# A change to a kernel

A Trainium2 kernel in raw Bass. Each change is traced through the code before it is run; then its result is given, and at the end why.

## The inputs

From the reference program:

~~~python
kernel_name = 'mk_adaln_ffn_d1_seqx_r4_6548fc'
_drawn_inputs = setup_inputs
def setup_inputs(seed: int=0):
    np.random.seed(seed)
    _w = jnp.asarray
    def _rec_inputs():
        import jax
        import jax.numpy as jnp
        _rk = jax.random.key(seed)
        x = -0.000125 + 0.9999 * jax.random.normal(jax.random.fold_in(_rk, 1), (2, 1024, 256), jnp.float32)
        _lenS = 1024 - jax.random.randint(jax.random.fold_in(_rk, 7), (2,), 0, max(1, 1024 // 4) + 1, jnp.int32)
        _lenS2 = 1024 - jax.random.randint(jax.random.fold_in(_rk, 8), (2,), 0, max(1, 1024 // 4) + 1, jnp.int32)
        cond_512 = 0.00782532 + 1.00527 * jax.random.normal(jax.random.fold_in(_rk, 11), (2, 128), jnp.float32)
        return (x, cond_512)
    x, cond_512 = _rec_inputs()
    def _L0_cond_setup():
        import jax, jax.numpy as jnp
        import numpy as np
        IN_DIM = 256
        OUT_DIM = 256
        MU_DIM = 128
        K = 30
        key = jax.random.key(seed)
        k1, k2, k3, k4, k5 = jax.random.split(key, 5)
        B, S = (16, 512)
        x = jax.random.normal(k1, (B, S, IN_DIM), dtype=jnp.float32)
        mu = jax.random.normal(k2, (B, MU_DIM), dtype=jnp.float32)
        W_dec = jax.random.normal(k3, (MU_DIM, (IN_DIM + 1) * K), dtype=jnp.float32) / np.sqrt(MU_DIM)
        b_dec = jax.random.normal(k4, ((IN_DIM + 1) * K,), dtype=jnp.float32) * 0.01
        V = jax.random.normal(k5, (K, OUT_DIM), dtype=jnp.float32) / np.sqrt(K)
        return {'x': x, 'mu': mu, 'W_dec': W_dec, 'b_dec': b_dec, 'V': V}
    _L0_cond_all = _L0_cond_setup()
    _L0_cond_in = {k: v for k, v in _L0_cond_all.items() if k in ('W_dec', 'b_dec', 'V')}
    del _L0_cond_all
    def _L0_ffn_setup():
        import jax, jax.numpy as jnp
        import numpy as np
        E = 8
        K = 2
        D = 256
        H = 256
        B, T = (2, 256)
        key = jax.random.key(seed)
        ks = jax.random.split(key, 6)
        s = 0.02
        return {'x': jax.random.normal(ks[0], (B, T, D), dtype=jnp.float32), 'gate_w': jax.random.normal(ks[1], (E, D), dtype=jnp.float32) * s, 'lb_bias': jnp.zeros((E,), dtype=jnp.float32), 'w1': jax.random.normal(ks[2], (E, H, D), dtype=jnp.float32) * s, 'w2': jax.random.normal(ks[3], (E, D, H), dtype=jnp.float32) * s, 'cfc': jax.random.normal(ks[4], (H, D), dtype=jnp.float32) * s, 'cproj': jax.random.normal(ks[5], (D, H), dtype=jnp.float32) * s}
    _L0_ffn_all = _L0_ffn_setup()
    _L0_ffn_in = {k: v for k, v in _L0_ffn_all.items() if k in ('gate_w', 'lb_bias', 'w1', 'w2', 'cfc', 'cproj')}
    del _L0_ffn_all
    return {'x': x, 'cond_512': cond_512, 'L0_cond_W_dec': _L0_cond_in['W_dec'], 'L0_cond_b_dec': _L0_cond_in['b_dec'], 'L0_cond_V': _L0_cond_in['V'], 'L0_ffn_gate_w': _L0_ffn_in['gate_w'], 'L0_ffn_lb_bias': _L0_ffn_in['lb_bias'], 'L0_ffn_w1': _L0_ffn_in['w1'], 'L0_ffn_w2': _L0_ffn_in['w2'], 'L0_ffn_cfc': _L0_ffn_in['cfc'], 'L0_ffn_cproj': _L0_ffn_in['cproj']}
def setup_inputs(seed=0):
    import zlib
    import numpy as np
    out = dict(_drawn_inputs(seed))
    spreads = {'L0_ffn_lb_bias': (0.0, 0.294)}
    factors = {'L0_cond_b_dec': 2.934}
    for name, (base, spread) in spreads.items():
        noise = np.random.default_rng([zlib.crc32(name.encode()), seed]).standard_normal(out[name].shape)
        drawn = base * np.exp(spread * noise) if base else spread * noise
        out[name] = jnp.asarray(drawn.astype(out[name].dtype))
    for name, factor in factors.items():
        out[name] = (out[name] * factor).astype(out[name].dtype)
    return out
~~~

## The kernel

This version passes the check below. Parts that the changes do not touch are left out, as marked.

~~~python
from contextlib import ExitStack
import concourse.bass as bass
from concourse import mybir
F32 = mybir.dt.float32
F32R = mybir.dt.float32r
F16 = mybir.dt.float16
I32 = mybir.dt.int32
ALU = mybir.AluOpType
ACT = mybir.ActivationFunctionType
X_AXIS = mybir.AxisListType.X
P = 128
BATCH, SEQ, D = 2, 1024, 256
N = BATCH * SEQ
E, H = 8, 256
MU, RANK = 128, 30
KD = D // P
CH = 512
NC = N // CH
CT = CH // P
G = 2
GN = N // G
GJ = GN // P
GC = NC // G
GT = (2 * GN + E * (P - 1)) // P
NT = G * GT
NQ = NT // 2
RING = 3
LANE = 32
WK = 4
WG = -(-RANK // WK)
MUZ = 2 * LANE - 1
ORING = 4
EW = KD * H + KD * D
BIG = 3.0e38
_WIDTHS = [("gate", KD * E), ("lb", E), ("rank_score", E), ("token", GJ), ("tile_no", GT),
           ("b_dec", D + 1), ("ident", P), ("V", BATCH * D)]
COL, _at = {}, 0
for _name, _width in _WIDTHS:
    COL[_name] = (_at, _at + _width)
    _at += _width
PACK = _at
F16_TRI, F16_ONES, F16_IOTA, F16_TILE, F16_PACK = 0, P, 2 * P, 3 * P, 3 * P + GT + GT % 2
def build_moe(nc, mu, small, small16, wdec, xT, xrows, experts, out):
    rows_dram = [nc.dram_tensor(f"cond_rows{g}", (GN, D), F32, kind="Internal").ap() for g in range(G)]
    y_dram = [nc.dram_tensor(f"expert_rows{g}", ((GT + 1) * P, D), F32, kind="Internal").ap() for g in range(G)]
    rows_v = [a.rearrange("(n t p) d -> n p t d", t=2, p=P) for a in rows_dram]
    y_v = [a.rearrange("(n t p) d -> n p t d", t=2, p=P) for a in y_dram]
    xrows_v = xrows.rearrange("(j p) d -> p j d", p=P)
    with ExitStack() as ctx:
        def sb(name, shape, dt=F32):
            return ctx.enter_context(nc.sbuf_tensor(name, shape, dt))
        def sem(name):
            return ctx.enter_context(nc.semaphore(name))
# ... lines 54 to 63 left out
        ut_sb = sb("ut_sb", [P, D + 1])
        bias = sb("bias", [P, KD, BATCH])
        scratch = sb("scratch", [P, ORING * 2 * D])
        orow = scratch[:, :].rearrange("p (s t d) -> p s t d", s=ORING, t=2)
        relu = scratch[:, 0:2 * H]
        hid = scratch[:, 2 * H:4 * H]
        xs_hl = sb("xs_hl", [P, 2, 2, KD, P], F32R)
        ht_hl = sb("ht_hl", [P, 2, 2, KD, P], F32R)
        sh_hl = sb("sh_hl", [P, 2, KD, CH], F32R)
        lg = sb("logits", [P, G, GJ, E])
        biased = sb("biased", [P, 2, GJ, E])
        best = sb("best", [P, 2, GJ])
        score = sb("score", [P, GJ, E])
        top_score = sb("top_score", [P, GJ])
        sel = sb("sel", [P, G, 2, GJ, E])
# ... lines 79 to 95 left out
        slot_i = sb("slot_i", [P, G, 2, GJ], I32)
# ... lines 97 to 99 left out
        acc = wreg[:, 0:N // P * D].rearrange("p (j d) -> p j d", d=D)
# ... lines 101 to 104 left out
        STAGE = (at + RING * 2 * D - N // P * D) // EW
# ... lines 106 to 109 left out
        def fin(g, j, c):
            if g == 0:
                return fin_xo[:, (2 * j + c) * D:(2 * j + c + 1) * D]
            if j < fin_fit:
                return wreg[:, fin_at + (2 * j + c) * D:fin_at + (2 * j + c + 1) * D]
            return orow[:, ORING - 2 + j - fin_fit, c, :]
        def col(name, rows=P):
            return pack[0:rows, COL[name][0]:COL[name][1]]
# ... lines 118 to 122 left out
        bank = [ctx.enter_context(nc.psum_tensor(f"bank{i}", [P, 512], F32)) for i in range(8)]
        route_ps = bank[0:2]
        pair_ps = bank[2:4]
        cond_ps = bank[4:8]
        x_ps, z_ps, ht_ps, y_ps = bank[4:8]
        out_ps = bank[6:8]
        small_loaded = sem("small_loaded")
        mu_loaded = sem("mu_loaded")
        wdec_loaded = [sem(f"wdec_loaded{i}") for i in range(WG)]
        x_loaded = [sem(f"x_loaded{c}") for c in range(NC)]
        stage_loaded = [sem(f"stage_loaded{i}") for i in range(STAGE)]
        xrows_loaded = sem("xrows_loaded")
        rows_written = [[sem(f"rows_written{g}{r}") for r in range(ORING)] for g in range(G)]
        gathered = [sem(f"gathered{r}") for r in range(RING)]
        y_written = [sem(f"y_written{r}") for r in range(RING)]
        edge_written = sem("edge_written")
        fin_loaded = [sem(f"fin_loaded{j}") for j in range(GJ)]
        out_written = sem("out_written")
        decoded = sem("decoded")
        param_done = sem("param_done")
        cond_done = sem("cond_done")
        logits_done = sem("logits_done")
        rows_done = sem("rows_done")
        counts_done = sem("counts_done")
        token_done = sem("token_done")
        sh1_done = sem("sh1_done")
        sh2_done = sem("sh2_done")
        xt_done = sem("xt_done")
        z_done = sem("z_done")
        htr_done = sem("htr_done")
        yps_done = sem("yps_done")
# ... lines 154 to 160 left out
        sh_hi = sem("sh_hi")
# ... lines 162 to 170 left out
        o_ready = sem("o_ready")
        o_lo = sem("o_lo")
# ... lines 173 to 177 left out
        squared = sem("squared")
        sh_lo = sem("sh_lo")
        xs_lo = sem("xs_lo")
        ht_lo = sem("ht_lo")
        acc_ready = sem("acc_ready")
        half_ready = sem("half_ready")
        out_ready = sem("out_ready")
        x_lo_pool = sem("x_lo_pool")
        w_lo = sem("w_lo")
        DVE_X = 3
        GAP = 1
        LAST = NQ - 1
        COUNTS_AT, TOKENS_AT = 1, 6
        HEAD = 2 + 2 * RING
        LOOPS = (NQ - HEAD - 1) // RING
        TAIL = range(HEAD + RING * LOOPS, NQ)
        BOUNDARY = (GT - 1) // 2
        assert GT % 2 == 1 and 0 < LOOPS and NT % 2 == 0 and GJ * 2 * 256 == NC * KD * CH
        def for_pairs(engine, body):
            for q in range(HEAD):
                body(q, q % RING, q // RING)
            with engine.Fori(0, LOOPS) as i:
                for q0 in range(HEAD, HEAD + RING):
                    body(RING * i + q0, q0 % RING, i + q0 // RING)
            for q in TAIL:
                body(q, q % RING, q // RING)
        def is_first(q):
            return isinstance(q, int) and q == 0
# ... lines 206 to 209 left out
        def _(sp):
            sp.dma_start(mu_sb[:, :], mu).then_inc(mu_loaded, 16)
            for n in range(WG):
                g = WG - 1 - n
                lo, hi = g * WK * (D + 1), min((g + 1) * WK, RANK) * (D + 1)
                sp.dma_start(wreg[:, lo:hi], wdec[:, lo:hi]).then_inc(wdec_loaded[n], 16)
                if n == 3:
                    sp.dma_start(pack[:, :], small).then_inc(small_loaded, 16)
                    sp.dma_start(pack16[:, :], small16).then_inc(small_loaded, 16)
            for c in range(NC):
                sp.dma_start(xo[:, c, :, :], xT[c]).then_inc(x_loaded[c], 16)
            for n in range(E + 1):
                if n < STAGE:
                    first = (N // P * D + (STAGE - 1 - n) * EW) // (WK * (D + 1))
                    sp.wait_ge(decoded, WG - first)
                else:
                    sp.wait_ge(w_hi, n - STAGE + 1)
                    sp.wait_ge(w_lo, n - STAGE + 1)
                e = (n + E) % (E + 1)
                sp.dma_start(stage[n % STAGE], experts[e]).then_inc(stage_loaded[n % STAGE], 16)
                if n == STAGE + 2:
                    sp.wait_ge(decoded, WG)
                    sp.dma_start(acc, xrows_v).then_inc(xrows_loaded, 16)
            def write_y(g, q, r, n, written=None):
                sp.wait_ge(y_copied, n)
                sp.dma_start(y_v[g][bass.ds(q - g * BOUNDARY, 1)].rearrange("a p t d -> p (a t) d"),
                             y_sb[:, r, :, :]).then_inc(y_written[r] if written is None else written, 16)
            def write_all(g, first, end):
                loops = (end - first) // RING
                with sp.Fori(0, loops) as i:
                    for u in range(RING):
                        write_y(g, RING * i + (first + u), (first + u) % RING, RING * i + (first + u + 1))
                for q in range(first + RING * loops, end):
                    write_y(g, q, q % RING, q + 1)
            write_all(0, 0, BOUNDARY)
            write_y(1, BOUNDARY, BOUNDARY % RING, BOUNDARY + 1, edge_written)
            sp.wait_ge(edge_written, 16)
            write_y(0, BOUNDARY, BOUNDARY % RING, BOUNDARY + 1)
            write_all(1, BOUNDARY + 1, NQ)
            for g in range(G):
                for j in range(GJ):
                    sp.wait_ge(out_ready, g * GJ + j + 1)
                    t0 = (g * GJ + j) * P
                    sp.dma_start(out[t0:t0 + P, :], fin(g, j, 1)).then_inc(out_written, 16)
            sp.wait_ge(out_written, 16 * G * GJ)
        @block.gpsimd
        def _(pool):
            for c in range(DVE_X, NC):
                pool.wait_ge(x_hi, c + 1)
                nc.gpsimd.tensor_tensor(xo_lo[:, c, :, :], xo[:, c, :, :], xo_hi[:, c, :, :].bitcast(F32),
                                        ALU.subtract).then_inc(x_lo_pool, 1)
            for n in range(E + 1):
                e = (n + E) % (E + 1)
                pool.wait_ge(w_hi, n + 1)
                nc.gpsimd.tensor_tensor(w_hl[:, e, 1, :], stage[n % STAGE], w_hl[:, e, 0, :].bitcast(F32),
                                        ALU.subtract).then_inc(w_lo, 1)
            def writes(r, pairs):
                return 16 * len(range(r, pairs, RING))
            def gather_y(g, j):
                for c in range(2):
                    nc.gpsimd.indirect_dma_start(
                        out=fin(g, j, c), out_offset=None, in_=y_dram[g],
                        in_offset=bass.IndirectOffsetOnAxis(ap=slot_i[:, g, c, j:j + 1], axis=0),
                    ).then_inc(fin_loaded[j], 16)
            pending = [(0, j) for j in range(GJ)]
            for q in range(NQ):
                for t in range(2):
                    s = 2 * q + t
                    g = s // GT
                    if s == 0:
                        pool.wait_ge(w_lo, E + 1)
                    if s % GT == 0:
                        pool.wait_ge(token_ready, g + 1)
                        for r in range(ORING):
                            pool.wait_ge(rows_written[g][r], 16 * (GJ // (2 * ORING)))
                    if t == 0 and q >= RING:
                        pool.wait_ge(xt_done, q - RING + 1)
                    nc.gpsimd.indirect_dma_start(
                        out=xs[:, q % RING, t, :], out_offset=None, in_=rows_dram[g],
                        in_offset=bass.IndirectOffsetOnAxis(ap=token_of[:, s:s + 1], axis=0),
                    ).then_inc(gathered[q % RING], 16)
                if q >= BOUNDARY + 6 and pending:
                    if pending[0] == (0, 0):
                        for r in range(RING):
                            pool.wait_ge(y_written[r], writes(r, BOUNDARY + 1))
                        pool.wait_ge(token_done, G)
                        pool.wait_ge(rows_done, G * GJ // 2)
                        pool.wait_ge(o_lo, NC)
                    for _ in range(2):
                        if pending:
                            gather_y(*pending.pop(0))
            while pending:
                gather_y(*pending.pop(0))
            for r in range(RING):
                pool.wait_ge(y_written[r], writes(r, NQ))
            for j in range(GJ):
                gather_y(1, j)
        @block.tensor
        def _(pe):
            mm = nc.tensor.matmul
            def split_product(dst, terms):
                last = None
                for n, ((s_hi, s_lo), (m_hi, m_lo)) in enumerate(terms):
                    mm(dst, s_hi, m_hi, start=(n == 0), stop=False)
                    mm(dst, s_hi, m_lo, start=False, stop=False)
                    last = mm(dst, s_lo, m_hi, start=False, stop=(n == len(terms) - 1))
                return last
# ... lines 317 to 342 left out
            def cond(c):
                b = c * CH // SEQ
                pe.wait_ge(x_hi, c + 1)
                if c < DVE_X:
                    pe.wait_ge(x_lo, c + 1)
                else:
                    pe.wait_ge(x_lo_pool, c + 1 - DVE_X)
                pe.wait_ge(cw_hi, b + 1)
                pe.wait_ge(cw_lo, b + 1)
                for m in range(KD):
                    n = KD * c + m
                    if n == 3:
                        pe.wait_ge(bias_ready, 1)
                    if n >= 4:
                        pe.wait_ge(o_ready, n - 3)
                    terms = [((cw_hl[:, b, 0, k * D + m * P:k * D + (m + 1) * P],
                               cw_hl[:, b, 1, k * D + m * P:k * D + (m + 1) * P]),
                              (xo_hi[:, c, k, :], xo_lo[:, c, k, :])) for k in range(KD)]
                    split_product(cond_ps[n % 4][:, :], terms).then_inc(cond_done, 1)
            def logits(c):
                g = c // GC
                pe.wait_ge(gate_hi, 1)
                pe.wait_ge(gate_lo, 1)
                pe.wait_ge(o_lo, c + 1)
                for t in range(CT):
                    j = c % GC * CT + t
                    n = 0
                    for k in range(KD):
                        for part in (xo_hi, xo_lo):
                            last = mm(route_ps[g][:, j * 2 * E:(j + 1) * 2 * E],
                                      part[:, c, k, t * P:(t + 1) * P],
                                      gate_hl[:, k, :, :].rearrange("p e s -> p (e s)"),
                                      start=(n == 0), stop=(n == 2 * KD - 1))
                            n += 1
                last.then_inc(logits_done, 1)
            def rows(g):
                for n in range(g * GJ // 2, (g + 1) * GJ // 2):
                    if n < 2:
                        pe.wait_ge(cw_lo, n + 1)
                    else:
                        pe.wait_ge(rows_copied, n - 1)
                    for t in range(2):
                        c, tt = (2 * n + t) // CT, (2 * n + t) % CT
                        for k in range(KD):
                            last = nc.tensor.transpose(pair_ps[n % 2][:, t * D + k * P:t * D + (k + 1) * P],
                                                       xo[:, c, k, tt * P:(tt + 1) * P], ident)
                    last.then_inc(rows_done, 1)
            def counts(g):
                pe.wait_ge(mask_ready, g + 1)
# ... lines 392 to 401 left out
            def tokens(g):
                for n in range(2 * GJ):
                    pe.wait_ge(onehot_ready, g * (2 * GJ + 1) + n + 2)
                    last = mm(route_ps[g][:, 0:GT], oh_lane[:, n, :], oh_token[:, n, :],
                              start=(n == 0), stop=(n == 2 * GJ - 1))
                last.then_inc(token_done, 1)
            def w_part(e, part, layer, k, m=None):
                lo = layer * KD * H + k * D
                return w_hl[:, e, part, lo:lo + D] if m is None else w_hl[:, e, part, lo + m * P:lo + (m + 1) * P]
            def shared_first(c):
                if c == 0:
                    pe.wait_ge(w_hi, 1)
                    pe.wait_ge(w_lo, 1)
                pe.wait_ge(o_lo, c + 1)
                for m in range(KD):
                    n = KD * c + m
                    if n < 2:
                        pe.wait_ge(rows_copied, G * GJ // 2)
                    else:
                        pe.wait_ge(squared, (n - 1) if n < KD * GAP + 2 else (n - 1) + NQ)
                    terms = [((w_part(E, 0, 0, k, m), w_part(E, 1, 0, k, m)),
                              (xo_hi[:, c, k, :], xo_lo[:, c, k, :])) for k in range(KD)]
                    split_product(pair_ps[n % 2][:, :], terms).then_inc(sh1_done, 1)
            def shared_second(c):
                pe.wait_ge(sh_hi, KD * (c + 1))
                pe.wait_ge(sh_lo, KD * (c + 1))
                for v in range(2):
                    n = 2 * c + v
                    if n < 2:
                        pe.wait_ge(o_ready, KD * NC)
                    elif n in (2 * GAP, 2 * GAP + 1):
                        pe.wait_ge(ht_lo, NQ)
                        pe.wait_ge(y_copied, NQ)
                    else:
                        pe.wait_ge(acc_ready, n - 1)
                    for t in range(2):
                        at_ = (2 * v + t) * P
                        terms = [((sh_hl[:, 0, k, at_:at_ + P], sh_hl[:, 1, k, at_:at_ + P]),
                                  (w_part(E, 0, 1, k), w_part(E, 1, 1, k))) for k in range(KD)]
                        last = split_product(out_ps[n % 2][:, t * D:(t + 1) * D], terms)
                    last.then_inc(sh2_done, 1)
            cond(0)
            cond(1)
            cond(2)
            logits(0)
            cond(3)
            logits(1)
            rows(0)
            counts(0)
            rows(1)
            shared_first(0)
            tokens(0)
            shared_second(0)
            logits(2)
            logits(3)
            def dyn_w(e, part, layer, k):
                lo = layer * KD * H + k * D
                return w_hl[:, bass.ds(e, 1), part, lo:lo + D]
            def transpose_x(r, n_gathered):
                pe.wait_ge(gathered[r], 32 * n_gathered)
                for t in range(2):
                    for k in range(KD):
                        last = nc.tensor.transpose(x_ps[:, (t * KD + k) * P:(t * KD + k + 1) * P],
                                                   xs[:, r, t, k * P:(k + 1) * P], ident)
                last.then_inc(xt_done, 1)
            def first_layer(experts_, q):
                pe.wait_ge(xs_lo, q + 1)
                pe.wait_ge(squared, KD * GAP + q)
                for t in range(2):
                    terms = [((xs_hl[:, 0, t, k, :], xs_hl[:, 1, t, k, :]),
# ... lines 472 to 474 left out
            def second_layer(experts_, q):
                pe.wait_ge(ht_lo, q + 1)
                if not is_first(q):
                    pe.wait_ge(y_copied, q)
                for t in range(2):
                    terms = [((ht_hl[:, 0, t, k, :], ht_hl[:, 1, t, k, :]),
                              (dyn_w(experts_[t], 0, 1, k), dyn_w(experts_[t], 1, 1, k))) for k in range(KD)]
                    last = split_product(y_ps[:, t * D:(t + 1) * D], terms)
                last.then_inc(yps_done, 1)
            def transpose_h(q):
                pe.wait_ge(squared, KD * GAP + q + 1)
                for t in range(2):
                    for k in range(KD):
                        last = nc.tensor.transpose(ht_ps[:, (t * KD + k) * P:(t * KD + k + 1) * P],
                                                   hid[:, t * H + k * P:t * H + (k + 1) * P], ident)
                last.then_inc(htr_done, 1)
            pe.wait_ge(w_lo, E + 1)
            pe.wait_ge(o_ready, KD * NC)
            pe.wait_ge(acc_ready, 2 * GAP)
            transpose_x(0, 1)
            def load_experts(first, pairs):
                regs = owner_regs[0:2 * pairs]
                pe.reg_load(regs, owner[0:1, bass.ds(2 * first, 2 * pairs)])
                values = [pe.snap(r, min_val=0, max_val=E - 1) for r in regs]
                return [values[2 * n:2 * n + 2] for n in range(pairs)]
            def tile_pair(q, slot, turn, now, before):
                first_layer(now, q)
                if not is_last(q):
                    transpose_x((slot + 1) % RING, turn + (slot + 1) // RING + 1)
                if not is_first(q):
                    second_layer(before, q - 1)
                transpose_h(q)
# ... lines 507 to 517 left out
                    q0 = HEAD + u
                    tile_pair(RING * i + q0, q0 % RING, i + q0 // RING, experts_of[u + 1], experts_of[u])
            experts_of = load_experts(TAIL[0] - 1, len(TAIL) + 1)
            for u, q in enumerate(TAIL):
                tile_pair(q, q % RING, q // RING, experts_of[u + 1], experts_of[u])
            second_layer(experts_of[-1], LAST)
            for c in range(GAP, NC):
                shared_first(c)
                shared_second(c)
        @block.scalar
        def _(act):
            copy = nc.scalar.activation
            def split_x(c):
                act.wait_ge(x_loaded[c], 16)
                copy(xo_hi[:, c, :, :], xo[:, c, :, :], ACT.Copy).then_inc(x_hi, 1)
            def split_w(n):
                e = (n + E) % (E + 1)
                act.wait_ge(stage_loaded[n % STAGE], 16 * (n // STAGE + 1))
                copy(w_hl[:, e, 0, :], stage[n % STAGE], ACT.Copy).then_inc(w_hi, 1)
            def split_o(c):
                act.wait_ge(o_ready, KD * (c + 1))
                copy(xo_hi[:, c, :, :], xo[:, c, :, :], ACT.Copy).then_inc(o_hi, 1)
            def copy_rows(n):
                g = 2 * n // GJ
                act.wait_ge(rows_done, n + 1)
                if n >= ORING:
                    act.wait_ge(rows_written[(n - ORING) // (GJ // 2)][n % ORING], 16)
                copy(orow[:, n % ORING, :, :], pair_ps[n % 2][:, :].rearrange("p (t d) -> p t d", d=D),
                     ACT.Copy).then_inc(rows_copied, 1)
                act.wait_ge(rows_copied, n + 1)
                act.dma_start(rows_v[g][n % (GJ // 2)], orow[:, n % ORING, :, :])\
                    .then_inc(rows_written[g][n % ORING], 16)
            def relu_unit(ps, produced, n_produced, n_squared):
                act.wait_ge(produced, n_produced)
                if n_squared is not None:
                    act.wait_ge(squared, n_squared)
                copy(relu[:, :], ps[:, :], ACT.Relu).then_inc(relu_done, 1)
            def split_shared(c, m, n):
                act.wait_ge(squared, n + 1)
                if c >= 1:
                    act.wait_ge(sh2_done, 2 * c)
                copy(sh_hl[:, 0, m, :], hid[:, :], ACT.Copy).then_inc(sh_hi, 1)
            act.wait_ge(small_loaded, 32)
            copy(gate_hl[:, :, :, 0], col("gate").rearrange("p (k e) -> p k e", e=E), ACT.Copy).then_inc(gate_hi, 1)
            for c in range(2):
                split_x(c)
            for b in range(BATCH):
                act.wait_ge(param_done, b + 1)
                copy(cw_hl[:, b, 0, :], pair_ps[b][:, :], ACT.Copy).then_inc(cw_hi, 1)
            for c in range(2, NC):
                split_x(c)
            split_w(0)
            split_w(1)
            split_o(0)
            split_o(1)
            split_w(2)
            split_w(3)
            split_o(2)
            for n in range(GJ // 2):
                copy_rows(n)
            split_w(4)
            split_w(5)
            split_o(3)
            for n in range(GJ // 2, GJ):
                copy_rows(n)
            split_w(6)
            act.wait_ge(lg_ready, 1)
            copy(gate_s[:, 0, :], lg[:, 0, :, :].rearrange("p j e -> p (j e)"), ACT.Sigmoid).then_inc(sigmoid_done, 1)
            split_w(7)
            split_w(8)
            for r in range(ORING):
                act.wait_ge(rows_written[1][r], 16 * (GJ // (2 * ORING)))
            for c in range(GAP):
                for m in range(KD):
                    n = KD * c + m
                    relu_unit(pair_ps[n % 2], sh1_done, n + 1, n if n else None)
                    split_shared(c, m, n)
            def split_xs(q):
                act.wait_ge(xt_done, q + 1)
                if not is_first(q):
                    act.wait_ge(z_done, q)
                copy(xs_hl[:, 0, :, :, :].rearrange("p t k n -> p (t k n)"), x_ps[:, :], ACT.Copy).then_inc(xs_hi, 1)
            def split_ht(q):
                act.wait_ge(htr_done, q + 1)
                if not is_first(q):
                    act.wait_ge(yps_done, q)
                copy(ht_hl[:, 0, :, :, :].rearrange("p t k n -> p (t k n)"), ht_ps[:, :], ACT.Copy).then_inc(ht_hi, 1)
            def copy_y(q, slot, turn):
                act.wait_ge(yps_done, q + 1)
                if not isinstance(turn, int) or turn > 0:
                    act.wait_ge(y_written[slot], 16 * turn)
                copy(y_sb[:, slot, :, :].rearrange("p t d -> p (t d)"), y_ps[:, :], ACT.Copy).then_inc(y_copied, 1)
            UNITS = KD * GAP
            def tile_pair(q, slot, turn):
                relu_unit(z_ps, z_done, q + 1, q + UNITS)
                if not is_last(q):
                    split_xs(q + 1)
                if not is_first(q):
                    copy_y(q - 1, (slot - 1) % RING, turn if slot else turn - 1)
                split_ht(q)
                if isinstance(q, int) and q == 2:
                    act.wait_ge(lg_ready, 2)
                    copy(gate_s[:, 1, :], lg[:, 1, :, :].rearrange("p j e -> p (j e)"),
                         ACT.Sigmoid).then_inc(sigmoid_done, 1)
            split_xs(0)
            for_pairs(act, tile_pair)
            copy_y(LAST, LAST % RING, LAST // RING)
            for c in range(GAP, NC):
                for m in range(KD):
                    n = KD * c + m
                    relu_unit(pair_ps[n % 2], sh1_done, n + 1, n + NQ)
                    split_shared(c, m, n + NQ)
        @block.vector
        def _(dve):
            tt, ts, stt, red = (nc.vector.tensor_tensor, nc.vector.tensor_scalar,
                                nc.vector.scalar_tensor_tensor, nc.vector.tensor_reduce)
            steps = [0]
            def step(ins):
                ins.then_inc(route_step, 1)
                steps[0] += 1
                dve.wait_ge(route_step, steps[0])
            def split_x(c):
                dve.wait_ge(x_hi, c + 1)
                tt(xo_lo[:, c, :, :], xo[:, c, :, :], xo_hi[:, c, :, :].bitcast(F32), ALU.subtract).then_inc(x_lo, 1)
            def add_bias(c):
                b = c * CH // SEQ
# ... lines 644 to 647 left out
            def split_o(c):
                dve.wait_ge(o_hi, c + 1)
                tt(xo_lo[:, c, :, :], xo[:, c, :, :], xo_hi[:, c, :, :].bitcast(F32), ALU.subtract).then_inc(o_lo, 1)
# ... lines 651 to 694 left out
            def one_hot_tiles(g):
                if g:
                    dve.wait_ge(token_done, g)
                step(tt(oh_tile[:, :, :], iota_tile.unsqueeze(1).to_broadcast([P, 2 * GJ, GT]),
                        tile_f[:, :, :].rearrange("p c j -> p (c j)").unsqueeze(2).to_broadcast([P, 2 * GJ, GT]),
                        ALU.is_equal))
                token = col("token")
                tt(oh_token[:, :, :].rearrange("p (c j) n -> p c j n", c=2),
                   oh_tile[:, :, :].rearrange("p (c j) n -> p c j n", c=2),
                   token.unsqueeze(1).unsqueeze(3).to_broadcast([P, 2, GJ, GT]), ALU.mult).then_inc(onehot_ready, 1)
            def one_hot_lanes(first, end):
                for n in range(first, end):
                    ts(oh_lane[:, n, :], iota_lane, lane_f[:, n // GJ, n % GJ:n % GJ + 1], None,
                       ALU.is_equal).then_inc(onehot_ready, 1)
            def owners(g):
                step(tt(owner_cmp[:, :, :],
                        pack[0:1, COL["tile_no"][0]:COL["tile_no"][1]].unsqueeze(2).to_broadcast([1, GT, E]),
                        scan[0:1, 3, 4:].unsqueeze(1).to_broadcast([1, GT, E]), ALU.is_ge))
                step(red(owner_f[:, :], owner_cmp[:, :, :], X_AXIS, ALU.add))
                step(ts(owner[:, g * GT:(g + 1) * GT], owner_f[:, :], float(E - 1), None, ALU.min))
                step(ts(slot_i[:, g, :, :], slot[:, :, :], float(g * P), None, ALU.add))
            def token_ids(g):
                dve.wait_ge(token_done, g + 1)
                nc.vector.tensor_copy(token_of[:, g * GT:(g + 1) * GT], route_ps[g][:, 0:GT]).then_inc(token_ready, 1)
            def weights(g):
# ... lines 720 to 727 left out
                step(tt(wgt[:, g, :, :], wgt[:, g, :, :], wsum[:, :].unsqueeze(1).to_broadcast([P, 2, GJ]), ALU.mult))
            def square(ps, n, n_free, free):
                dve.wait_ge(relu_done, n + 1)
                if free is not None:
                    dve.wait_ge(free, n_free)
                stt(hid[:, :], ps[:, :], 0.0, relu[:, :], ALU.max, ALU.mult).then_inc(squared, 1)
            def shared_unit(c, m, n, n_free, free):
                square(pair_ps[(KD * c + m) % 2], n, n_free, free)
                dve.wait_ge(sh_hi, KD * c + m + 1)
                tt(sh_hl[:, 1, m, :], hid[:, :], sh_hl[:, 0, m, :].bitcast(F32), ALU.subtract).then_inc(sh_lo, 1)
            def add_shared(n):
                dve.wait_ge(xrows_loaded, 16)
                dve.wait_ge(sh2_done, n + 1)
                tt(acc[:, 2 * n:2 * n + 2, :], out_ps[n % 2][:, :].rearrange("p (t d) -> p t d", d=D),
                   acc[:, 2 * n:2 * n + 2, :], ALU.add).then_inc(acc_ready, 1)
            dve.wait_ge(small_loaded, 32)
            step(nc.vector.memset(scan[:, :, :], 0.0))
            dve.wait_ge(gate_hi, 1)
            tt(gate_hl[:, :, :, 1], col("gate").rearrange("p (k e) -> p k e", e=E),
               gate_hl[:, :, :, 0].bitcast(F32), ALU.subtract).then_inc(gate_lo, 1)
            dve.wait_ge(decoded, WG)
            tt(ut_sb[:, :], route_ps[0][:, 0:D + 1], col("b_dec"), ALU.add).then_inc(ut_ready, 1)
            for c in range(2):
                split_x(c)
# ... lines 752 to 758 left out
            for c in range(2, DVE_X):
                split_x(c)
            dve.wait_ge(bias_ready, 1)
            add_bias(0)
            add_bias(1)
# ... lines 764 to 768 left out
            split_o(2)
            add_bias(3)
            place_experts(0)
            place_slots(0)
            one_hot_tiles(0)
            one_hot_lanes(0, 2 * GJ)
            token_ids(0)
            split_o(3)
            UNITS = KD * GAP
            for c in range(GAP):
                for m in range(KD):
                    n = KD * c + m
                    shared_unit(c, m, n, n, sh_lo if n else None)
            owners(0)
            for n in range(2 * GAP):
                add_shared(n)
            def route_beside(q, place):
                if place == 0:
                    if q == 0:
                        choose_best(1)
                    if q == 1:
                        weights(0)
                    if q == 2:
                        place_slots(1)
                    if q in (3, 4, 5):
                        one_hot_lanes(5 * (q - 3), 5 * (q - 3) + 2)
                    if q == 6:
                        owners(1)
                    if q == 7:
                        token_ids(1)
                if place == 1:
                    if q == 0:
                        choose_second(1)
                    if q == 1:
                        place_experts(1)
                    if q == 2:
                        one_hot_tiles(1)
                    if q in (3, 4, 5):
                        one_hot_lanes(5 * (q - 3) + 2, min(5 * (q - 3) + 5, 2 * GJ))
                    if q == 6:
                        one_hot_lanes(2 * GJ - 1, 2 * GJ)
                    if q == 7:
                        weights(1)
            def split_xs(q):
                dve.wait_ge(xs_hi, q)
                tt(xs_hl[:, 1, :, :, :].rearrange("p t k n -> p (t k n)"), x_ps[:, :],
                   xs_hl[:, 0, :, :, :].rearrange("p t k n -> p (t k n)").bitcast(F32), ALU.subtract)\
                    .then_inc(xs_lo, 1)
            def split_ht(q):
                dve.wait_ge(ht_hi, q)
                tt(ht_hl[:, 1, :, :, :].rearrange("p t k n -> p (t k n)"), ht_ps[:, :],
                   ht_hl[:, 0, :, :, :].rearrange("p t k n -> p (t k n)").bitcast(F32), ALU.subtract)\
                    .then_inc(ht_lo, 1)
# ... lines 822 to 827 left out
                    split_xs(q + 2)
                if isinstance(q, int) and q < HEAD:
                    route_beside(q, 0)
                split_ht(q + 1)
                if isinstance(q, int) and q < HEAD:
                    route_beside(q, 1)
            split_xs(1)
            for_pairs(dve, tile_pair)
            def combine(g, j):
                dve.wait_ge(acc_ready, (g * GJ + j) // 2 + 1)
                dve.wait_ge(fin_loaded[j], 32 * (g + 1))
                stt(fin(g, j, 0), fin(g, j, 0), wgt[:, g, 0, j:j + 1], acc[:, g * GJ + j, :],
                    ALU.mult, ALU.add).then_inc(half_ready, 1)
                dve.wait_ge(half_ready, g * GJ + j + 1)
                stt(fin(g, j, 1), fin(g, j, 1), wgt[:, g, 1, j:j + 1], fin(g, j, 0),
                    ALU.mult, ALU.add).then_inc(out_ready, 1)
            ready = [j for j in range(CT * GAP)]
            for c in range(GAP, NC):
                for m in range(KD):
                    n = KD * c + m
                    shared_unit(c, m, n + NQ, NQ if n == UNITS else n, htr_done if n == UNITS else sh_lo)
                    for _ in range(2):
                        if ready:
                            combine(0, ready.pop(0))
                add_shared(2 * c)
                add_shared(2 * c + 1)
                if c < GC:
                    ready += [CT * c + t for t in range(CT)]
            for j in range(GJ):
                combine(1, j)
def kernel(x, cond_512, L0_cond_W_dec, L0_cond_b_dec, L0_cond_V, L0_ffn_gate_w, L0_ffn_lb_bias,
           L0_ffn_w1, L0_ffn_w2, L0_ffn_cfc, L0_ffn_cproj):
    import numpy as np
    import concourse.bacc as bacc
# ... lines 862 to 880 left out
    put("lb", np.tile(arr(L0_ffn_lb_bias), (P, 1)))
    put("rank_score", np.tile(np.arange(E, 0, -1, dtype=np.float32), (P, 1)))
    put("token", (np.arange(GJ)[None, :] * P + np.arange(P)[:, None]).astype(np.float32))
    put("tile_no", np.tile(np.arange(GT, dtype=np.float32), (P, 1)))
# ... lines 885 to 898 left out
    args = [nc.dram_tensor(k, a.shape, mybir.dt.from_np(a.dtype), kind="ExternalInput").ap()
            for k, a in arrays.items()]
    out = nc.dram_tensor("out_dram", (N, D), F32, kind="ExternalOutput").ap()
# ... lines 902 to 905 left out
~~~

## The check

Each version is built for the chip and then run in the instruction-level simulator with its race detector on. The run must end, and the outputs must be finite and agree with the reference within bounds. A version can fail by a data race, a semaphore race, a deadlock, NaN or inf, wrong values, a read of memory that it has not written, or a refusal by the build. The simulator fills memory that was never written with NaN and refuses most reads of bytes that still belong to an earlier tile. The race detector takes semaphore waits and drains, with what follows from them, as order. Queue order serves between TensorE's matmuls and transposes, except in the row-tile case below; on another engine it does not order a compute instruction's write after an earlier compute instruction's read, whatever the distance. It also counts as data races, when nothing orders them, two engines on one PSUM bank and 32-partition quadrant, reads included; two matmuls from different row tiles of one tiling mode into one bank and quadrant; and two Pool instructions in which different Q7 cores both read or both write the same 16 partitions, the cores being counted from each operand's start partition. A wait on an engine's compute instruction covers its earlier compute instructions. Most reads of SBUF or PSUM bytes last written under another tensor's name are refused, padding included.

## Change 1, to the kernel above

~~~diff
--- before.py
+++ after.py
@@ -30,6 +30,7 @@
 WG = -(-RANK // WK)
 MUZ = 2 * LANE - 1
 ORING = 4
+GAP = 1
 EW = KD * H + KD * D
 BIG = 3.0e38
 _WIDTHS = [("gate", KD * E), ("lb", E), ("rank_score", E), ("token", GJ), ("tile_no", GT),
@@ -67,9 +68,12 @@
         orow = scratch[:, :].rearrange("p (s t d) -> p s t d", s=ORING, t=2)
         relu = scratch[:, 0:2 * H]
         hid = scratch[:, 2 * H:4 * H]
-        xs_hl = sb("xs_hl", [P, 2, 2, KD, P], F32R)
-        ht_hl = sb("ht_hl", [P, 2, 2, KD, P], F32R)
-        sh_hl = sb("sh_hl", [P, 2, KD, CH], F32R)
+        pair_hl = sb("pair_hl", [P, 2, 2, 2, KD, P], F32R)
+        xs_hl, ht_hl = pair_hl[:, 0], pair_hl[:, 1]
+        sh_own = sb("sh_hl", [P, 2, KD, CH], F32R)
+        sh_pair = pair_hl[:, :, :, :, :, :].rearrange("p a h t k n -> p a h (t k n)")
+        def sh_hl(c):
+            return sh_pair if c >= GAP and (c - GAP) % 2 else sh_own
         lg = sb("logits", [P, G, GJ, E])
         biased = sb("biased", [P, 2, GJ, E])
         best = sb("best", [P, 2, GJ])
@@ -126,6 +130,8 @@
         cond_ps = bank[4:8]
         x_ps, z_ps, ht_ps, y_ps = bank[4:8]
         out_ps = bank[6:8]
+        def first_ps(c, m):
+            return pair_ps[m] if c % 2 else bank[4 + m]
         small_loaded = sem("small_loaded")
         mu_loaded = sem("mu_loaded")
         wdec_loaded = [sem(f"wdec_loaded{i}") for i in range(WG)]
@@ -185,7 +191,6 @@
         x_lo_pool = sem("x_lo_pool")
         w_lo = sem("w_lo")
         DVE_X = 3
-        GAP = 1
         LAST = NQ - 1
         COUNTS_AT, TOKENS_AT = 1, 6
         HEAD = 2 + 2 * RING
@@ -227,9 +232,7 @@
                     sp.wait_ge(w_lo, n - STAGE + 1)
                 e = (n + E) % (E + 1)
                 sp.dma_start(stage[n % STAGE], experts[e]).then_inc(stage_loaded[n % STAGE], 16)
-                if n == STAGE + 2:
-                    sp.wait_ge(decoded, WG)
-                    sp.dma_start(acc, xrows_v).then_inc(xrows_loaded, 16)
+            sp.dma_start(acc, xrows_v).then_inc(xrows_loaded, 16)
             def write_y(g, q, r, n, written=None):
                 sp.wait_ge(y_copied, n)
                 sp.dma_start(y_v[g][bass.ds(q - g * BOUNDARY, 1)].rearrange("a p t d -> p (a t) d"),
@@ -265,13 +268,18 @@
                                         ALU.subtract).then_inc(w_lo, 1)
             def writes(r, pairs):
                 return 16 * len(range(r, pairs, RING))
-            def gather_y(g, j):
-                for c in range(2):
-                    nc.gpsimd.indirect_dma_start(
-                        out=fin(g, j, c), out_offset=None, in_=y_dram[g],
-                        in_offset=bass.IndirectOffsetOnAxis(ap=slot_i[:, g, c, j:j + 1], axis=0),
-                    ).then_inc(fin_loaded[j], 16)
-            pending = [(0, j) for j in range(GJ)]
+            def gather_y(g, j, c):
+                if (g, j, c) == (0, 0, 0):
+                    for r in range(RING):
+                        pool.wait_ge(y_written[r], writes(r, BOUNDARY + 1))
+                    pool.wait_ge(token_done, G)
+                    pool.wait_ge(rows_done, G * GJ // 2)
+                    pool.wait_ge(o_lo, NC)
+                nc.gpsimd.indirect_dma_start(
+                    out=fin(g, j, c), out_offset=None, in_=y_dram[g],
+                    in_offset=bass.IndirectOffsetOnAxis(ap=slot_i[:, g, c, j:j + 1], axis=0),
+                ).then_inc(fin_loaded[j], 16)
+            pending = [(0, j, c) for j in range(GJ) for c in range(2)]
             for q in range(NQ):
                 for t in range(2):
                     s = 2 * q + t
@@ -288,22 +296,15 @@
                         out=xs[:, q % RING, t, :], out_offset=None, in_=rows_dram[g],
                         in_offset=bass.IndirectOffsetOnAxis(ap=token_of[:, s:s + 1], axis=0),
                     ).then_inc(gathered[q % RING], 16)
-                if q >= BOUNDARY + 6 and pending:
-                    if pending[0] == (0, 0):
-                        for r in range(RING):
-                            pool.wait_ge(y_written[r], writes(r, BOUNDARY + 1))
-                        pool.wait_ge(token_done, G)
-                        pool.wait_ge(rows_done, G * GJ // 2)
-                        pool.wait_ge(o_lo, NC)
-                    for _ in range(2):
-                        if pending:
-                            gather_y(*pending.pop(0))
-            while pending:
-                gather_y(*pending.pop(0))
+                if q >= BOUNDARY + 5:
+                    gather_y(*pending.pop(0))
+            for g, j, c in pending:
+                gather_y(g, j, c)
             for r in range(RING):
                 pool.wait_ge(y_written[r], writes(r, NQ))
             for j in range(GJ):
-                gather_y(1, j)
+                for c in range(2):
+                    gather_y(1, j, c)
         @block.tensor
         def _(pe):
             mm = nc.tensor.matmul
@@ -377,6 +378,7 @@
                 last.then_inc(logits_done, 1)
             def rows(g):
                 for n in range(g * GJ // 2, (g + 1) * GJ // 2):
+                    pe.wait_ge(o_ready, KD * (2 * n // CT + 1))
                     if n < 2:
                         pe.wait_ge(cw_lo, n + 1)
                     else:
@@ -415,13 +417,18 @@
                 pe.wait_ge(o_lo, c + 1)
                 for m in range(KD):
                     n = KD * c + m
-                    if n < 2:
+                    if c == 0:
+                        pe.wait_ge(o_ready, KD * GC + m + 1)
+                    elif c == 1:
                         pe.wait_ge(rows_copied, G * GJ // 2)
+                    elif c == 2:
+                        pe.wait_ge(xs_lo, NQ)
+                        pe.wait_ge(squared, KD * GAP + NQ)
                     else:
-                        pe.wait_ge(squared, (n - 1) if n < KD * GAP + 2 else (n - 1) + NQ)
+                        pe.wait_ge(squared, n - 3 + NQ)
                     terms = [((w_part(E, 0, 0, k, m), w_part(E, 1, 0, k, m)),
                               (xo_hi[:, c, k, :], xo_lo[:, c, k, :])) for k in range(KD)]
-                    split_product(pair_ps[n % 2][:, :], terms).then_inc(sh1_done, 1)
+                    split_product(first_ps(c, m)[:, :], terms).then_inc(sh1_done, 1)
             def shared_second(c):
                 pe.wait_ge(sh_hi, KD * (c + 1))
                 pe.wait_ge(sh_lo, KD * (c + 1))
@@ -436,7 +443,7 @@
                         pe.wait_ge(acc_ready, n - 1)
                     for t in range(2):
                         at_ = (2 * v + t) * P
-                        terms = [((sh_hl[:, 0, k, at_:at_ + P], sh_hl[:, 1, k, at_:at_ + P]),
+                        terms = [((sh_hl(c)[:, 0, k, at_:at_ + P], sh_hl(c)[:, 1, k, at_:at_ + P]),
                                   (w_part(E, 0, 1, k), w_part(E, 1, 1, k))) for k in range(KD)]
                         last = split_product(out_ps[n % 2][:, t * D:(t + 1) * D], terms)
                     last.then_inc(sh2_done, 1)
@@ -444,15 +451,15 @@
             cond(1)
             cond(2)
             logits(0)
+            logits(1)
             cond(3)
-            logits(1)
             rows(0)
             counts(0)
+            shared_first(0)
             rows(1)
-            shared_first(0)
+            logits(2)
             tokens(0)
             shared_second(0)
-            logits(2)
             logits(3)
             def dyn_w(e, part, layer, k):
                 lo = layer * KD * H + k * D
@@ -482,6 +489,8 @@
                     last = split_product(y_ps[:, t * D:(t + 1) * D], terms)
                 last.then_inc(yps_done, 1)
             def transpose_h(q):
+                if is_first(q):
+                    pe.wait_ge(acc_ready, 2 * GAP)
                 pe.wait_ge(squared, KD * GAP + q + 1)
                 for t in range(2):
                     for k in range(KD):
@@ -490,7 +499,6 @@
                 last.then_inc(htr_done, 1)
             pe.wait_ge(w_lo, E + 1)
             pe.wait_ge(o_ready, KD * NC)
-            pe.wait_ge(acc_ready, 2 * GAP)
             transpose_x(0, 1)
             def load_experts(first, pairs):
                 regs = owner_regs[0:2 * pairs]
@@ -521,8 +529,10 @@
             for u, q in enumerate(TAIL):
                 tile_pair(q, q % RING, q // RING, experts_of[u + 1], experts_of[u])
             second_layer(experts_of[-1], LAST)
+            shared_first(GAP)
             for c in range(GAP, NC):
-                shared_first(c)
+                if c + 1 < NC:
+                    shared_first(c + 1)
                 shared_second(c)
         @block.scalar
         def _(act):
@@ -554,9 +564,11 @@
                 copy(relu[:, :], ps[:, :], ACT.Relu).then_inc(relu_done, 1)
             def split_shared(c, m, n):
                 act.wait_ge(squared, n + 1)
-                if c >= 1:
-                    act.wait_ge(sh2_done, 2 * c)
-                copy(sh_hl[:, 0, m, :], hid[:, :], ACT.Copy).then_inc(sh_hi, 1)
+                if c == GAP + 1:
+                    act.wait_ge(yps_done, NQ)
+                elif c >= 1:
+                    act.wait_ge(sh2_done, 2 * max(c - 1, GAP))
+                copy(sh_hl(c)[:, 0, m, :], hid[:, :], ACT.Copy).then_inc(sh_hi, 1)
             act.wait_ge(small_loaded, 32)
             copy(gate_hl[:, :, :, 0], col("gate").rearrange("p (k e) -> p k e", e=E), ACT.Copy).then_inc(gate_hi, 1)
             for c in range(2):
@@ -573,24 +585,27 @@
             split_w(2)
             split_w(3)
             split_o(2)
-            for n in range(GJ // 2):
-                copy_rows(n)
             split_w(4)
+            copy_rows(0)
+            copy_rows(1)
             split_w(5)
-            split_o(3)
+            copy_rows(2)
+            copy_rows(3)
+            split_w(6)
             for n in range(GJ // 2, GJ):
                 copy_rows(n)
-            split_w(6)
+                if n == GJ // 2:
+                    split_o(3)
+                    split_w(7)
             act.wait_ge(lg_ready, 1)
             copy(gate_s[:, 0, :], lg[:, 0, :, :].rearrange("p j e -> p (j e)"), ACT.Sigmoid).then_inc(sigmoid_done, 1)
-            split_w(7)
             split_w(8)
             for r in range(ORING):
                 act.wait_ge(rows_written[1][r], 16 * (GJ // (2 * ORING)))
             for c in range(GAP):
                 for m in range(KD):
                     n = KD * c + m
-                    relu_unit(pair_ps[n % 2], sh1_done, n + 1, n if n else None)
+                    relu_unit(first_ps(c, m), sh1_done, n + 1, n if n else None)
                     split_shared(c, m, n)
             def split_xs(q):
                 act.wait_ge(xt_done, q + 1)
@@ -625,7 +640,7 @@
             for c in range(GAP, NC):
                 for m in range(KD):
                     n = KD * c + m
-                    relu_unit(pair_ps[n % 2], sh1_done, n + 1, n + NQ)
+                    relu_unit(first_ps(c, m), sh1_done, n + 1, n + NQ)
                     split_shared(c, m, n + NQ)
         @block.vector
         def _(dve):
@@ -732,9 +747,9 @@
                     dve.wait_ge(free, n_free)
                 stt(hid[:, :], ps[:, :], 0.0, relu[:, :], ALU.max, ALU.mult).then_inc(squared, 1)
             def shared_unit(c, m, n, n_free, free):
-                square(pair_ps[(KD * c + m) % 2], n, n_free, free)
+                square(first_ps(c, m), n, n_free, free)
                 dve.wait_ge(sh_hi, KD * c + m + 1)
-                tt(sh_hl[:, 1, m, :], hid[:, :], sh_hl[:, 0, m, :].bitcast(F32), ALU.subtract).then_inc(sh_lo, 1)
+                tt(sh_hl(c)[:, 1, m, :], hid[:, :], sh_hl(c)[:, 0, m, :].bitcast(F32), ALU.subtract).then_inc(sh_lo, 1)
             def add_shared(n):
                 dve.wait_ge(xrows_loaded, 16)
                 dve.wait_ge(sh2_done, n + 1)
@@ -772,16 +787,14 @@
             place_slots(0)
             one_hot_tiles(0)
             one_hot_lanes(0, 2 * GJ)
+            owners(0)
             token_ids(0)
-            split_o(3)
             UNITS = KD * GAP
             for c in range(GAP):
                 for m in range(KD):
                     n = KD * c + m
                     shared_unit(c, m, n, n, sh_lo if n else None)
-            owners(0)
-            for n in range(2 * GAP):
-                add_shared(n)
+            split_o(3)
             def route_beside(q, place):
                 if place == 0:
                     if q == 0:
@@ -831,6 +844,8 @@
                 split_ht(q + 1)
                 if isinstance(q, int) and q < HEAD:
                     route_beside(q, 1)
+            for n in range(2 * GAP):
+                add_shared(n)
             split_xs(1)
             for_pairs(dve, tile_pair)
             def combine(g, j):
@@ -841,18 +856,20 @@
                 dve.wait_ge(half_ready, g * GJ + j + 1)
                 stt(fin(g, j, 1), fin(g, j, 1), wgt[:, g, 1, j:j + 1], fin(g, j, 0),
                     ALU.mult, ALU.add).then_inc(out_ready, 1)
-            ready = [j for j in range(CT * GAP)]
+            def unit(c, m):
+                n = KD * c + m
+                shared_unit(c, m, n + NQ, NQ if n == UNITS else n, htr_done if n == UNITS else sh_lo)
+            unit(GAP, 0)
+            unit(GAP, 1)
             for c in range(GAP, NC):
-                for m in range(KD):
-                    n = KD * c + m
-                    shared_unit(c, m, n + NQ, NQ if n == UNITS else n, htr_done if n == UNITS else sh_lo)
-                    for _ in range(2):
-                        if ready:
-                            combine(0, ready.pop(0))
+                if c + 1 < NC:
+                    unit(c + 1, 0)
+                    unit(c + 1, 1)
                 add_shared(2 * c)
                 add_shared(2 * c + 1)
                 if c < GC:
-                    ready += [CT * c + t for t in range(CT)]
+                    for j in range(GJ):
+                        combine(0, j)
             for j in range(GJ):
                 combine(1, j)
 def kernel(x, cond_512, L0_cond_W_dec, L0_cond_b_dec, L0_cond_V, L0_ffn_gate_w, L0_ffn_lb_bias,
~~~

### Trace

1. Hunks in the diff's order.
- `GAP` moves to module level.
- `xs_hl` and `ht_hl` become halves of one tensor `pair_hl`. `sh_hl(c)` picks `sh_pair` (those bytes) or `sh_own`.
- `first_ps(c, m)`: banks 4 and 5 for even c, `pair_ps` for odd c.
- SP: the `acc` load goes after all expert loads and loses `wait_ge(decoded, WG)`.
- Pool: `gather_y` handles one c, its waits move inside, and it starts at q = 16 with one gather per q.
- PE: `rows` gains an `o_ready` wait, `shared_first` gets new waits, the prologue is reordered, the `acc_ready` wait moves into `transpose_h`, and the tail is software-pipelined.
- ACT: `split_shared` waits change; `split_w`, `copy_rows` and `split_o` are reordered.
- DVE: `owners(0)`, `split_o(3)` and `add_shared` move; the tail is reordered.

2. Constants: GT = 3064 // 128 = 23, NQ = 23, BOUNDARY = 11, KD = 2, NC = 4, GJ = 8, WG = 8. `add_bias`, `counts`, `first_layer`, `tile_pair` (in part), `place_experts`, `choose_best` and others are partly left out; nothing is guessed about them.

3. Shapes of the alias. `pair_hl` is [P, 2, 2, 2, KD, P], so `pair_hl[:, 0]` is [P, 2, 2, KD, P], as before. `sh_pair` merges the contiguous (t k n) = 2·2·128 = 512 and is [P, 2, 2, 512], the same as `sh_own` with (part, k, CH). Total size is unchanged and there is one tensor name, so no read crosses names. `sh_pair` serves only c = 2: (2-1)%2 = 1, while c = 1 and c = 3 give 0.

4. Is `pair_hl` free when c = 2 writes it? ACT writes part 0 (the `xs_hl` bytes) after `wait_ge(yps_done, NQ)`. The 23rd `yps_done` is `second_layer(..., LAST)`, after every `first_layer` in PE order, so PE reads of both halves are covered. DVE reads in `split_xs` and `split_ht` precede the square that `act.wait_ge(squared, n + 1)` covers. DVE then writes part 1 (the `ht_hl` bytes) after `dve.wait_ge(sh_hi, KD * c + m + 1)`, which carries ACT's `yps_done` wait; its own earlier reads are ordered through `ht_lo`, PE, ACT and `sh_hi`. Closed.

5. `sh_own` reuse. For c = 1, `2 * max(0, 1)` = 2, so `shared_second(0)` is done. For c = 3, `2 * max(2, 1)` = 4, so `shared_second(1)` is done; c = 2 did not use it. Closed by counts.

6. Banks of `shared_first`.
- c = 0: bank 4 last held cond n = 4 and bank 5 n = 5. The waits are `KD * GC + m + 1` = 5 and 6, the increments for those units; cond(3) uses banks 6 and 7.
- c = 1: `pair_ps` after rows_copied 8.
- c = 2: `xs_lo` 23 frees bank 4 (ACT's read precedes it through `xs_hi`), and `squared` 25 = 2 + 23 frees bank 5.
- c = 3: n = 6 and 7 wait 26 and 27. Unit n = 2 is square 26 and n = 3 is 27, the last readers of `pair_ps[0]` and `pair_ps[1]`.

All match. The PSUM rule of the Trainium skill, that any two engines in one bank and quadrant collide, reads included, is met.

7. With the `acc_ready` wait gone before `transpose_x(0, 1)`, can bank 4 be overwritten under a reader? Its readers are the relu and square of unit (0, 0). `shared_second(0)` already waited `sh_lo` 2 on PE, behind both squares and their `relu_done`. Banks 6 and 7 are read by `add_shared`; the first later writer is `transpose_h(0)`, which now waits `acc_ready` 2, and `second_layer(0)` follows it in PE order. Closed. `load_experts` also lost that wait, but `owners(0)` now precedes the shared units on DVE and is waited by `step`, so `sh_lo` 2 covers `owner`.

8. SP: does anything still order the `acc` write after the decode reads of `wreg`? The last stage load alone waits only WG - 4096 // 1028 = 5. The old code needed n == STAGE + 2 inside range(9) for `xrows_loaded` to rise at all, so STAGE ≤ 6, and n = 8 waits `w_hi` at least 3. On ACT, `split_w(0)` follows `act.wait_ge(param_done, b + 1)`. The printed DVE line `dve.wait_ge(decoded, WG)` precedes `ut_ready`; the PE wait between `ut_ready` and `param_done` is not printed. In any case the param matmuls depend on that output and follow the decode on PE. The removed wait is implied.

9. Prologue cycles.
- PE `logits(1)` ahead of cond(3) needs `o_lo` 2. That needs ACT `split_o(1)` and `o_ready` 4, from cond(0) and cond(1), already issued. DVE waits on cond(3) only in `add_bias(3)`, after `split_o(2)`.
- `rows(0)` waits `o_ready` 2, 2, 4, 4 and `rows(1)` 6, 6, 8, 8: exactly the chunks transposed.
- `rows(1)`, n = 7 needs `rows_copied` 6, hence ACT's `split_o(3)`, which needs `o_ready` 8 from `add_bias(3)`; that precedes `place_experts(0)`.
- `tokens(0)` follows `logits(2)`, which needs only `o_lo` 3 from `split_o(2)`. `token_ids(0)` then passes, and the shared units and `split_o(3)` release `shared_second(0)` and `logits(3)`.
- ACT's moved `split_w` calls wait on stage loads that need only earlier `w_hi` and `w_lo`.

No cycle.

10. Does `logits(2)`, now before `tokens(0)`, clobber something? It writes `route_ps[1]`; `tokens(0)` and `token_ids(0)` use `route_ps[0]`. The bank used by `counts(0)` is left out and stays open.

11. Pool. At q = 16 `gather_y(0, 0, 0)` waits for pairs 0 to 11; slot 2 needs 64 from q = 2, 5, 8, 11. The `xs` gathers through 16 are already issued, so those pairs can finish. Seven gathers run in the loop (q = 16 to 22) and nine after it; `fin_loaded[j]` still gets 32 per group. The overwrite of `xo` keeps its `rows_done`, `o_lo` and `token_done` waits. `slot_i` is written by `owners(0)` before the first `token_ready`. Could group 1's increments meet the `32` wait? Group 1's gathers are issued only after every y write, on the same queue after group 0's; no wait separates the two groups, as no wait did before. This remains a small risk, not a new one.

12. Tail. PE: first(1), first(2), second(1), first(3), second(2), second(3). DVE: units 1 and 2, add 2 and 3, combine group 0, unit 3, add 4 and 5, add 6 and 7. ACT runs units 2 to 7 in order. Unit 4 needs `sh1_done` 5, issued before `shared_second(1)`; c = 3 on ACT waits `sh2_done` 4, also earlier on PE. `combine(0, 7)` needs `acc_ready` 4, present after `add_shared(3)`. From unit 3 on, `hid` reuse waits `sh_lo` ≥ n, which follows ACT's read through `sh_hi`. No cycle and no early overwrite.

13. Weighing. No fault is met in the printed lines. The riskiest new access is the c = 2 write into `pair_hl`, closed by `act.wait_ge(yps_done, NQ)` and carried to DVE by `sh_hi`. The remaining doubt is the unseen bank of `counts` and the shared `fin_loaded` semaphores. The version is expected to pass.

Verdict before the run: it passes the check (chance of passing: 86 in 100).

### Result

The version failed with a semaphore race.

~~~text
SemaphoreRace: DVE (I-3767) waits for semaphore $136 fin_loaded3 >= 32, which can be met by Pool (I-427) (incremented it to 16), Pool (I-430) (incremented it to 32) and also by Pool (I-478) (incremented it to 48), Pool (I-481) (incremented it to 64): on hardware the wait may pass after either.
~~~

## Trying a fix

DVE's wait in `combine(0, 3)` for `fin_loaded3` >= 32 counts Pool I-427 and I-430, the group 0 gathers of j = 3. I-478 and I-481 are the group 1 gathers on that semaphore, ordered after neither. Step 11 raised this, but its "not a new one" is wrong. Formerly two j per q from q = 17 put all group 0 gathers ahead of q = 21's `xs` gathers; their completion likely carried the order through the last y writes to Pool. Now `if q >= BOUNDARY + 5:` issues one gather per q. (0, 3, 0) follows the last `xs` gather at q = 22, and the rest follow the loop, so j = 3 to 7 are exposed. A repair must put group 1's increments after group 0's; a Pool wait does so without eight further semaphores.

~~~diff
--- before.py
+++ after.py
@@ -304,4 +304,5 @@
                 pool.wait_ge(y_written[r], writes(r, NQ))
             for j in range(GJ):
+                pool.wait_ge(fin_loaded[j], 32)
                 for c in range(2):
                     gather_y(1, j, c)
~~~

For every j, Pool issues the group 1 gathers only once `fin_loaded[j]` holds both group 0 increments. Both later increments then follow the counted ones, so neither DVE's wait for 32 nor Pool's own can be met early. No cycle arises: the awaited gathers are already issued and need nothing from group 1. The `64` wait is unchanged. What remains is a fault hidden in the tail, such as a late combine or output, and it looks unlikely. Chance of passing: 90 in 100.

The patched version passed the check.

The run confirms that the new Pool wait removes the race; it was not run on a chip. The patch cures the fault. It gives up some overlap: group 1's gathers for a `j`, and all Pool work behind them, wait until group 0's for that `j` have landed. For `j` = 0 to 2 the earlier order already sufficed. The "must" of the try is too strict: increments ordered after DVE's wait would be safe too, and a semaphore per group and `j` would end the sharing and keep that overlap.

## Why change 1 failed

A wait on DMA increments like these may pass on an uncounted one unless that one is ordered after the wait or after the counted ones. The Trainium skill's DMA page has the hazard: DMAs in flight on one semaphore fill each other's count, with stale data seen on trn2, so a chip could read unlanded rows (not run). Before the change, `writes(r, NQ)` reached back through `y_written`, `y_copied` and `gathered` past all of group 0.

The trace in hindsight. Step 11 went wrong. It asked the right question, "Could group 1's increments meet the `32` wait?", and closed it with "no wait separates the two groups, as no wait did before. This remains a small risk, not a new one."

The step took the old ordering to be absent, without placing the old group 0 gathers against the last `xs` gather. It had already counted seven gathers in the loop and nine after it. The order of issue in both versions, set beside the last `xs` gathers, shows which ones the final `y_written` waits reach: all sixteen in the old code, and the first six in the new.

"On the same queue after group 0's" is issue order and could not close the question. Step 13 then kept the shared semaphores as a doubt and forecast a pass. Its "No fault is met in the printed lines" was false: the gather loops and the `fin_loaded` waits that make the race are printed. The patched version supplies the missing order with a Pool wait on `fin_loaded[j]`.

To carry over. When a change moves DMAs later on a queue and they share a semaphore with a later batch, check what still orders that batch's increments after the earlier ones, or after the wait that counts those: for instance a wait before the batch, directly on the semaphore or on something that follows from the earlier DMAs' completion. If nothing does, the later batch's increments can meet that wait early.
